# A change to a kernel

A Trainium2 kernel in raw Bass. Each change is traced through the code before it is run; then its result is given, and at the end why.

## The inputs

From the reference program:

~~~python
kernel_name = 'mk_adaln_d1_jaxref_r8_4675e3'
~~~

The reference program's inputs, by name, type and shape:

~~~text
L0_attn_x: float32 [16, 256, 128]
L0_attn_Wq: float32 [8, 128, 16]
L0_attn_bq: float32 [8, 16]
L0_attn_Wk: float32 [8, 128, 16]
L0_attn_bk: float32 [8, 16]
L0_attn_Wv: float32 [8, 128, 16]
L0_attn_bv: float32 [8, 16]
L0_attn_Wc2q: float32 [8, 16, 8]
L0_attn_bc2q: float32 [8, 8]
L0_attn_Wo: float32 [128, 128]
L0_attn_bo: float32 [128]
L0_attn_g1: float32 [128]
L0_attn_beta1: float32 [128]
L0_attn_g2: float32 [128]
L0_attn_beta2: float32 [128]
L0_attn_W1: float32 [128, 512]
L0_attn_b1: float32 [512]
L0_attn_Wm: float32 [512, 8]
L0_attn_bm: float32 [8]
L0_attn_Wqo: float32 [8, 512]
L0_attn_bqo: float32 [512]
L0_attn_W2: float32 [512, 128]
L0_attn_b2: float32 [128]
L0_ffn_W_exp: float32 [128, 512]
L0_ffn_b_exp: float32 [512]
L0_ffn_up_weights: float32 [9, 256, 2, 2]
L0_ffn_up_bias: float32 [512]
L0_ffn_down_weights: float32 [9, 256, 2, 2]
L0_ffn_W_con: float32 [512, 128]
L0_ffn_b_con: float32 [128]
L0_ffn_down_bias: float32 [128]
L0_c: float32 [16, 128]
L0_wmod: float32 [128, 768]
~~~

## The kernel

This version passes the check below. Parts that the changes do not touch are left out, as marked.

~~~python
from contextlib import ExitStack
import concourse.bass as bass
from concourse import mybir
F32 = mybir.dt.float32
F16 = mybir.dt.float16
ALU = mybir.AluOpType
ACT = mybir.ActivationFunctionType
AX = mybir.AxisListType
P = 128
B, S, D = 16, 256, 128
H, HD, NQ = 8, 16, 8
FF = 512
PB = 2
PAIRS = B // PB
TOK = PB * S
T = TOK // P
CH = FF // P
STAGES = 9
BLOCK_STAGES = 7
# ... lines 20 to 43 left out
LAST = {
# ... lines 45 to 47 left out
    "act": "T_f2 T_f3 P_e1/1 P_at/0 P_at/1 P_x1/0 P_x1/1 P_sin/0 P_sin/1 P_tanh/1 P_tanh/0 P_qe/0 "
           "P_qe/1 T_z/0 T_z/1 T_f0/0 T_f0/1 T_f1/0 T_f1/1 T_f2/0 T_f2/1 T_f3/0 T_f3/1",
    "dve": "P_o0/0 P_o1/1 P_u/0 P_u/1 P_x1/0 P_x1/1 T_out P_qm/0 P_rr/0 P_qm/1 P_rr/1 P_tanh/0 "
# ... lines 51 to 57 stand in the diff
A_sum A_agg A_var A_rstd A_xh A_tp h_ready A_qkmm A_qk1 A_qk2 A_n2 A_qk3 A_rn A_qn A_qmm q_ready A_kmm k_ready
A_vmm v_ready A_hi A_lo A_tq A_tk qf_ready kf_ready
fid_mm sin_done tile_read cw_mm exp_done av_done o_ready
P_tO P_rec P_at P_tat P_atF P_umm P_s1 P_g1 P_v1 P_r1 P_xh1 P_tx1 P_x1F P_qmm P_qm P_rr P_sin P_tanh P_qe
# ... lines 62 to 71 stand in the diff
        eng.wait_ge(sem, count)
def build(nc, a, out):
    ctx = ExitStack()
    with ctx:
        def sb(name, shape, dt=F32):
            return ctx.enter_context(nc.sbuf_tensor(name, shape, dt))
        def pb(name, shape, dt=F32):
            return ctx.enter_context(nc.psum_tensor(name, shape, dt))
        s = {name: ctx.enter_context(nc.semaphore(name)) for name in SEMS}
        ident = sb("ident", [P, P])
# ... lines 82 to 89 left out
        wup = sb("wup", [P, FF])
        wdn = sb("wdn", [P, CH, P])
        cols = sb("cols", [P, 14])
        bup = sb("bup", [P, CH])
# ... lines 94 to 98 left out
        BQ, BK, BV, BO, G1, BETA1, B1, UPB = 0, 1, 2, 3, 4, 5, 6, 10
# ... lines 100 to 103 left out
        rows = [sb(f"rows{i}", [P, PB, 4, D]) for i in range(2)]
# ... lines 105 to 135 left out
        sines = sb("sines", [P, 2, 1024])
# ... lines 137 to 139 left out
        at_T = sb("at_T", [P, T, D])
        at_F = sb("at_F", [P, TOK])
        xh1 = sb("xh1", [P, T, D])
        x1_F = sb("x1_F", [P, TOK])
# ... lines 144 to 150 left out
        vv = sb("vv", [P, T, D])
        xB = sb("xB", [P, T, D])
        x2 = sb("x2", [P, T, D])
        x2c = sb("x2c", [P, T, D])
        z = sb("z", [P, T, D])
        h2_F = sb("h2_F", [P, TOK])
        g_F = sb("g_F", [P, CH, TOK])
        o_T = sb("o_T", [P, T, D])
        score = [pb(f"score{i}", [P, 1024]) for i in range(2)]
        av = pb("av", [P, 512])
        ca_ = pb("chainA", [P, 512])
        cp_ = pb("chainP", [P, 512])
# ... lines 163 to 185 stand in the diff
        bcast1 = xh1[:, 3, :]
        sT = x2[:, 0, 0:B]
        wqT = x2[:, 1, :]
        wkT = x2[:, 2, :]
        blk = x2[:, 3, 0:64]
        bc2q_row = x2[:, 3, 64:128]
        wm = x2c[:, 0, 0:CH * NQ].rearrange("p (c q) -> p c q", c=CH)
# ... lines 193 to 200 left out
        vec16 = vv[0:B, :, :]
        b1_cols = o_T[:, :, :]
        one = sb("one", [1, 1])
# ... lines 204 to 206 left out
        head_mask = sb("head_mask", [P, H])
        wc2q = sb("wc2q", [P, NQ])
# ... lines 209 to 218 stand in the diff
        def batches(h):
            return range(PB) if h is None else range(h, h + 1)
        def tile_slice(h):
            return slice(0, T) if h is None else slice(2 * h, 2 * h + 2)
        def batch_slice(h):
            return slice(0, PB) if h is None else slice(h, h + 1)
# ... lines 225 to 245 left out
        def last_step(chain_p, chain_t, step):
            if "/" not in step:
                chain_t(step, PAIRS - 2, 0)
            else:
                step, h = step.split("/")
# ... lines 251 to 269 stand in the diff
            with eng.If(unmet > 0):
                with eng.Fori(0, PAIRS // 2) as i:
# ... lines 272 to 276 left out
        def _(sp):
            def load(dst, src, sem="w_first"):
                sp.dma_start(dst, src).then_inc(s[sem], 16)
            def rest(dst, src):
                load(dst, src, "w_rest")
            def x_load(dst, sem, n, at):
                sp.dma_start(dst[:, :, :], x_d[at]).then_inc(s[sem], 16)
# ... lines 284 to 291 left out
            at = 0
# ... lines 293 to 299 left out
            load(wc2q[:, :], a["L0_attn_Wc2q"].rearrange("h d q -> (h d) q"))
            load(bc2q_row, a["L0_attn_bc2q"].rearrange("h q -> (h q)").partition_broadcast(P))
            load(wv[:, :].rearrange("f (h d) -> f h d", h=H), a["L0_attn_Wv"].rearrange("h f d -> f h d"))
            for j, name in enumerate(("L0_attn_g2", "L0_attn_beta2", "L0_ffn_b_con", "L0_ffn_down_bias")):
                rest(vec16[:, j, :], a[name].partition_broadcast(B))
            rest(w1, a["L0_attn_W1"])
            rest(wm, a["L0_attn_Wm"].rearrange("(c k) q -> k c q", c=CH))
# ... lines 307 to 332 stand in the diff
                mod_in(n, base)
            def mod_in(n, base=0):
                need(sp, s["h_ready"], n)
                sp.dma_start(modA[:, :, :], mod_cols[:, bass.ds(PB * (n - base), PB), 0:3]).then_inc(s["modA_in"], 16)
            def prev_in(n, q, base=0):
                need(sp, s["P_xB"], n)
                x_load(x_p, "xp_in", n, n - base)
# ... lines 340 to 343 left out
            def modP_in(n, base=0):
                need(sp, s["T_h2"], n)
                sp.dma_start(modP[:, :, :], mod_cols[:, bass.ds(PB * (n - base), PB), 3:5]).then_inc(s["modP_in"], 16)
            def queries_out(n, q):
                sp.wait_ge(s["q_ready"], n + 1)
                for h in range(H):
                    at = 32 * (h % 4)
                    sp.dma_start(q_R[q][at:at + HD, h // 4, :], q_F[q][HD * h:HD * h + HD, :])\
                      .then_inc(s["qR_in"], 16)
            def keys_out(n, q):
                sp.wait_ge(s["k_ready"], n + 1)
                for h in range(H):
                    at = 32 * (h % 4)
                    sp.dma_start(k_R[q][at:at + HD, h // 4, :], k_F[HD * h:HD * h + HD, :])\
                      .then_inc(s["kR_in"], 16)
            def store(n, base=0):
                sp.wait_ge(s["T_out"], n + 1)
                sp.dma_start(out_d[n - base], o_T[:, :, :]).then_inc(s["stored"], 16)
            def body(n, q, prev, last, nxt):
                for step in PLAN["sp"].split():
# ... lines 364 to 370 left out
                        prev_in(n, q)
                    elif step == "queries" and nxt:
# ... lines 373 to 406 stand in the diff
                body(2 * i + 2, 0, True, True, True)
                body(2 * i + 3, 1, True, True, True)
# ... lines 409 to 412 left out
            for h in range(PB):
                sp.wait_ge(*due("T_out", PAIRS, h))
                sp.dma_start(out_d[PAIRS - 1][:, tile_slice(h), :], o_T[:, tile_slice(h), :])\
                  .then_inc(s["stored"] if h else s["L_stored"], 16)
            sp.wait_ge(s["L_stored"], 16)
            sp.wait_ge(s["stored"], 16 * (PAIRS + 1))
# ... lines 419 to 425 left out
            general_pass(sp, general, lambda: sp.wait_ge(s["stored"], 16 * (2 * PAIRS + 1)))
        @block.tensor
        def _(pe):
            mm = nc.tensor.matmul
            def transposes(bank, tiles, eye=ident, first=0):
                for t, tile in enumerate(tiles, first):
                    last = nc.tensor.transpose(bank[:, P * t:P * t + P], tile, eye[:, :])
                return last
            def first_products():
                pe.wait_ge(s["w_ident"], 4)
                pe.wait_ge(s["pr_silu"], 1)
                nc.tensor.transpose(cp_[:, 0:B], c_silu, ident[0:B, 0:B]).then_inc(s["pr_mm"], 1)
                chain_a("A_h", 0, 0)
                pe.wait_ge(s["pr_ev"], 1)
# ... lines 440 to 444 left out
                last.then_inc(s["pr_mm"], 1)
                pe.wait_ge(s["w_first"], 16 * FIRST_LOADS)
                transposes(cx_, [wq[:, :], wk[:, :]])
                nc.tensor.transpose(av[:, 0:14], vec_rows, ident[0:14, 0:14]).then_inc(s["pr_mm"], 1)
                pe.wait_ge(s["pr_ev"], 3)
                mm(score[0][:, 512:513], wo[:, :], cols[:, BV:BV + 1], start=True, stop=True)\
                        .then_inc(s["pr_mm"], 1)
                pe.wait_ge(s["pr_ev"], 5)
                mm(score[0][:, 0:64], wqT, blk, start=True, stop=True)
                mm(score[0][:, 64:128], wkT, blk, start=True, stop=True)
                mm(score[0][:, 128:192], bcasts, blk, start=True, stop=True)
                mm(score[0][:, 192:256], bcast1, blk, start=True, stop=True).then_inc(s["pr_mm"], 1)
            def rest_transposes():
                pe.wait_ge(s["w_rest"], 16 * REST_LOADS)
                transposes(cx_, [w1[:, P * c:P * c + P] for c in range(CH)]).then_inc(s["pr_mm"], 1)
                for c in range(CH):
# ... lines 461 to 469 stand in the diff
                    mm(av[:, 0:NQ], w1T[:, P * c:P * c + P], wm[:, c, :], start=c == 0, stop=c == CH - 1)
                for c in range(CH):
                    last = mm(av[:, NQ:2 * NQ], b1_cols[:, c, :], wm[:, c, :], start=c == 0, stop=c == CH - 1)
                last.then_inc(s["pr_mm"], 1)
                pe.wait_ge(s["pr_ev"], 8)
# ... lines 475 to 487 stand in the diff
                    need(pe, s["qf_ready"], n)
                    need(pe, s["T_g"], CH * (n - 2))
                    transposes(ca_, [xh[:, t, :] for t in range(T)]).then_inc(s["A_tp"], 1)
                elif step == "A_qk":
                    pe.wait_ge(s["h_ready"], n + 1)
                    if first(n):
                        pe.wait_ge(s["pr_ev"], 6)
# ... lines 495 to 497 left out
                elif step == "A_q":
                    pe.wait_ge(s["A_qk1"], n + 1)
                    mm(ca_[:, :], wq[:, :], h_F[q][:, :], start=True, stop=True).then_inc(s["A_qmm"], 1)
                elif step == "A_k":
                    pe.wait_ge(s["q_ready"], n + 1)
                    mm(ca_[:, :], wk[:, :], h_F[q][:, :], start=True, stop=True).then_inc(s["A_kmm"], 1)
# ... lines 504 to 508 left out
                elif step in ("A_tk", "A_tq"):
                    side = step == "A_tk"
                    pe.wait_ge(s["v_ready" if side else "kf_ready"], n + 1)
                    pe.wait_ge(s["A_lo"], 2 * n + 2 - side)
                    for g in range(2):
                        for t in range(T):
                            at = H * t + 4 * g
# ... lines 516 to 519 left out
            def chain_p(step, n, q, h=None):
                bank = bank_p(h)
# ... lines 522 to 569 left out
            def chain_t(step, n, q, h=None, alone=False):
                bank = bank_t(h)
# ... lines 572 to 597 left out
            def norm_rows(n, m):
# ... lines 599 to 603 left out
                for u in range(2):
                    for k in range(2):
                        c = H * (2 * (m // 4) + k) + 2 * (m % 4) + u
                        at = S * u + P * k
# ... lines 608 to 610 left out
            def shifts(n, q, m):
# ... lines 612 to 614 left out
                for u in range(2):
                    h = 2 * (m % 4) + u
                    for k in range(2):
                        at = 32 * (h % 4)
# ... lines 619 to 623 left out
            def cosines(n, q, m):
# ... lines 625 to 628 left out
                for k in range(2):
                    for u in range(2):
                        h = 2 * (m % 4) + u
                        at = 32 * (h % 4)
# ... lines 633 to 636 left out
            def dots(n, q, m, general=False):
# ... lines 638 to 644 left out
                for k in range(2):
                    for u in range(2):
                        h = 2 * (m % 4) + u
                        at = 512 * u + S * k
# ... lines 649 to 653 left out
                        else:
                            for i in range(2):
                                half = score[m % 2][:, at + P * i:at + P * i + P]
# ... lines 657 to 671 left out
            def body(n, q, prev, last, nxt, general=False):
# ... lines 673 to 685 left out
                for k in range(2 * TILES):
                    if k < TILES:
                        if general:
                            norm_rows(n, k)
                        cosines(n, q, k)
# ... lines 691 to 710 stand in the diff
                body(2 * i + 2, 0, True, True, True)
                body(2 * i + 3, 1, True, True, True)
            body(PAIRS - 2, 0, True, True, True)
            body(PAIRS - 1, 1, True, True, False)
            for step in LAST["pe"].split():
# ... lines 716 to 725 left out
            mm(av[0:1, 0:1], n_good[:, :], ones_col[:, :], start=True, stop=True).then_inc(s["flag_mm"], 1)
            general_pass(pe, general)
        @block.scalar
        def _(act):
            fn = nc.scalar.activation
            act.wait_ge(s["ones_ready"], 1)
            act.wait_ge(s["w_mod"], 16 * 2)
            fn(c_silu, c_sb, ACT.Silu).then_inc(s["pr_silu"], 1)
            def chain_a(step, n, q):
                if step == "A_h":
                    if first(n):
                        act.wait_ge(s["pr_mod"], 1)
# ... lines 738 to 741 left out
                    for b in range(PB):
                        src = ca_[:, S * b:S * b + S]
# ... lines 744 to 758 left out
                elif step in ("A_hk", "A_hq"):
                    side = int(step == "A_hk")
# ... lines 761 to 789 left out
            def chain_t(step, n, q, h=None, alone=False):
# ... lines 791 to 797 left out
                elif step != "T_out":
                    c = int(step[3])
                    act.wait_ge(*due("T_up", CH * n + c + 1, h, c + 1))
                    fn(g_F[:, c, toks(h)], bank_up(h, c, alone)[:, toks(h)], ACT.Gelu, bias=bup[:, c:c + 1])\
                        .then_inc(sem("T_g", h), 1)
            def body(n, q, prev, last, nxt, general=False):
# ... lines 804 to 817 left out
                for k in range(2 * TILES):
                    m = k % TILES
                    if k < TILES:
# ... lines 821 to 824 left out
                        need(act, s["tile_read"],
                             2 * TILES * n + m - 1 if m >= 2 else 2 * TILES * (n - 1) + m + TILES - 1)
                        fn(sines[:, m % 2, :], score[m % 2][:, :], ACT.Sin, scale=SIN_SCALE).then_inc(s["sin_done"], 1)
                    else:
# ... lines 829 to 834 stand in the diff
            body(1, 1, True, False, True)
            with act.Fori(0, (PAIRS - 4) // 2) as i:
# ... lines 837 to 840 left out
            for step in LAST["act"].split():
# ... lines 842 to 856 left out
        def _(dve):
# ... lines 858 to 868 left out
            def taken(n_mm):
                dve.wait_ge(s["pr_mm"], n_mm)
            def scalars():
                taken(1)
                v.tensor_copy(sT, cp_[:, 0:B]).then_inc(s["pr_ev"], 1)
# ... lines 874 to 878 left out
                v.tensor_copy(mod_cols[:, :, 1], score[1][:, B:2 * B]).then_inc(s["pr_ev"], 1)
                taken(3)
                v.tensor_copy(cols[:, :], av[:, 0:14]).then_inc(s["pr_ev"], 1)
                v.tensor_copy(x2[:, 1:3, :].rearrange("p a b -> p (a b)"), cx_[:, 0:256]).then_inc(s["pr_ev"], 1)
                dve.wait_ge(s["pr_ev"], 3)
# ... lines 884 to 886 left out
                v.tensor_tensor(blk.rearrange("p (h q) -> p h q", h=H), wc2q[:, :].unsqueeze(1).broadcast_to([P, H, NQ]),
                                head_mask[:, :].unsqueeze(2).broadcast_to([P, H, NQ]), ALU.mult)\
                    .then_inc(s["pr_ev"], 1)
                taken(4)
                v.tensor_tensor(rec[:, 0:1], score[0][:, 512:513], cols[:, BO:BO + 1], ALU.add).then_inc(s["pr_bo"], 1)
                dve.wait_ge(s["pr_bo"], 1)
                v.tensor_scalar(mod_cols[:, :, 2], mod_cols[:, :, 1], rec[:, 0:1], None, ALU.add)\
                        .then_inc(s["pr_mod"], 1)
                taken(5)
                v.tensor_copy(wqk[:, :], score[0][:, 0:P])
                v.tensor_tensor(bqk_row[:, :].rearrange("p (s c) -> p s c", s=2),
                                score[0][:, P:2 * P].rearrange("p (s c) -> p s c", s=2),
                                bc2q_row.unsqueeze(1).broadcast_to([P, 2, 64]), ALU.add).then_inc(s["pr_ev"], 1)
            def gates():
                dve.wait_ge(s["w_rest"], 16 * REST_LOADS)
                v.tensor_scalar(gate_s, gate, 0.0, 2.0, ALU.is_ge, ALU.mult)
                v.scalar_tensor_tensor(gate_rows[:, 0:2, :], gate, -1.0, gate, ALU.mult, ALU.max)
                v.tensor_tensor(vec16[:, 2, :], vec16[:, 2, :], vec16[:, 3, :], ALU.add).then_inc(s["pr_c"], 1)
                dve.wait_ge(s["pr_c"], 1)
                v.tensor_scalar(gate, gate_rows[:, 0:2, :], 0.25, None, ALU.max).then_inc(s["pr_c"], 1)
                dve.wait_ge(s["pr_c"], 2)
                v.scalar_tensor_tensor(gate_s, gate_s, -1.0, gate, ALU.add, ALU.mult).then_inc(s["pr_c"], 1)
                dve.wait_ge(s["pr_c"], 3)
                v.tensor_tensor(gate_rows[:, 0, :], gate_s[:, 0, :], vec16[:, 0, :], ALU.mult)
                v.tensor_tensor(gate_rows[:, 1, :], gate_s[:, 0, :], vec16[:, 1, :], ALU.mult)
                v.tensor_copy(gate_rows[:, 2, :], gate_s[:, 1, :])
                v.tensor_tensor(gate_rows[:, 3, :], gate_s[:, 1, :], vec16[:, 2, :], ALU.mult).then_inc(s["pr_rows"], 1)
            def rest_weights():
                for i in range(CH):
                    v.tensor_scalar(b1_cols[:, i, :], ident[:, :], 0.0, cols[:, B1 + i:B1 + i + 1], ALU.mult, ALU.add)
                taken(6)
# ... lines 918 to 954 stand in the diff
                for t in tiles_in(h):
                    last = v.bn_stats(stat[c][:, t, :], tiles[t])
# ... lines 957 to 962 left out
                v.tensor_tensor(mean, even, odd, ALU.add).then_inc(sem(sem_agg, h), 1)
                dve.wait_ge(*due(sem_agg, 3 * n + 1, h, 1))
                v.scalar_tensor_tensor(square, square, 0.25, square, ALU.mult, ALU.mult).then_inc(sem(sem_agg, h), 1)
                v.tensor_scalar(mean, mean, 0.5, None, ALU.mult).then_inc(sem(sem_agg, h), 1)
# ... lines 967 to 976 left out
            def chain_a(step, n, q):
# ... lines 978 to 984 left out
                elif step == "A_qk":
                    dve.wait_ge(s["A_qkmm"], n + 1)
                    need(dve, s["A_qn"], 2 * n)
                    v.tensor_tensor(qk[:, :, :, :], ca_[:, :].rearrange("p (t s c) -> p s t c", t=T, s=2),
                                    bqk_row[:, :].rearrange("p (s c) -> p s c", s=2).unsqueeze(2)
                                    .broadcast_to([P, 2, T, 64]), ALU.add).then_inc(s["A_qk1"], 1)
# ... lines 991 to 1001 left out
                elif step in ("A_lk", "A_lq"):
                    side = int(step == "A_lk")
# ... lines 1004 to 1014 left out
            def chain_p(step, n, q, h=None):
                bank, ts, bs, am = bank_p(h), tile_slice(h), batch_slice(h), amps(h)
# ... lines 1017 to 1108 left out
            def maxima(n, m):
# ... lines 1110 to 1116 left out
                v.tensor_scalar(top[:, :], shrink[:, 0:4], -1.0, None, ALU.mult).then_inc(s["G_neg"], 1)
            def body(n, q, prev, last, nxt, general=False):
# ... lines 1119 to 1129 left out
                if general:
                    v.tensor_tensor(norms[:, :], n2c[:, :], rn[:, :], ALU.mult).then_inc(s["G_norm"], 1)
                for k in range(2 * TILES):
# ... lines 1133 to 1137 left out
                    if k < TILES:
                        dve.wait_ge(s["sin_done"], TILES * n + m + 1)
                        need(dve, s["av_done"], 4 * n)
                        v.scalar_tensor_tensor(prob[:, m, :], sines[:, m % 2, :], 10.0, score[m % 2][:, :],
                                               ALU.add, ALU.mult).then_inc(s["tile_read"], 1)
                    else:
                        dve.wait_ge(s["cw_mm"], TILES * n + m + 1)
# ... lines 1145 to 1154 stand in the diff
                    scalars()
# ... lines 1156 to 1167 stand in the diff
                body(2 * i + 2, 0, True, True, True)
                body(2 * i + 3, 1, True, True, True)
            body(PAIRS - 2, 0, True, True, True)
            body(PAIRS - 1, 1, True, True, False)
            for step in LAST["dve"].split():
# ... lines 1173 to 1185 left out
            v.tensor_reduce(n_good[:, :], good[:, :], AX.X, ALU.add).then_inc(s["flag_sum"], 1)
            dve.wait_ge(s["flag_mm"], 1)
            v.tensor_scalar(flag[:, :], av[0:1, 0:1], 96.0 * P - 0.5, None, ALU.is_lt).then_inc(s["flag_ready"], 1)
            general_pass(dve, general)
        @block.gpsimd
        def _(pool):
            g = nc.gpsimd
            g.memset(ident[:, :], 0.0).then_inc(s["w_ident"], 1)
# ... lines 1194 to 1197 left out
            for eye in (ident, ident16):
                g.affine_select(out=eye[:, :], in_=eye[:, :], compare_op=ALU.not_equal, fill=1.0,
                                base=0, pattern=[[-1, P]], channel_multiplier=1).then_inc(s["w_ident"], 1)
            g.affine_select(out=head_mask[:, :], in_=head_mask[:, :], compare_op=ALU.is_ge, fill=0.0,
                            base=0, pattern=[[-HD, H]], channel_multiplier=1).then_inc(s["w_ident"], 1)
            pool.wait_ge(s["w_ident"], 6)
# ... lines 1204 to 1215 stand in the diff
                if step == "A_stats":
                    pool.wait_ge(s["A_var"], n + 1)
                    power(rstd["A"][:, :], var["A"][:, :], s["A_rstd"])
                elif step == "A_n2":
                    pool.wait_ge(s["A_qk3"], n + 1)
                    for side in (1, 0):
                        half = slice(32 * side, 32 * side + 32)
                        power(rn[:, half], n2c[:, half], s["A_rn"])
                        pool.wait_ge(s["A_rn"], 2 * n + 2 - side)
# ... lines 1225 to 1255 left out
            def body(n, q, prev, last, nxt, general=False):
# ... lines 1257 to 1264 left out
                        elif step[0] == "A" and nxt:
                            chain_a(step, n + 1, 1 - q)
# ... lines 1267 to 1283 stand in the diff
                body(2 * i + 2, 0, True, True, True)
                body(2 * i + 3, 1, True, True, True)
            body(PAIRS - 2, 0, True, True, True)
            body(PAIRS - 1, 1, True, True, False)
            for step in LAST["pool"].split():
# ... lines 1289 to 1317 left out
~~~

## The check

Each version is built for the chip and then run in the instruction-level simulator with its race detector on. The run must end, and the outputs must be finite and agree with the reference within bounds. A version can fail by a data race, a semaphore race, a deadlock, NaN or inf, wrong values, a read of memory that it has not written, or a refusal by the build. The simulator fills memory that was never written with NaN and refuses most reads of bytes that still belong to an earlier tile.

## Change 1, to the kernel above

~~~diff
--- before.py
+++ after.py
@@ -51,7 +51,7 @@
            "P_tanh/1 P_y/0 P_v/0 P_y/1 P_x2/0 P_v/1 P_x2/1 P_z/0 P_z/1 T_out/0 T_out/1",
     "pool": "P_o0/0 P_u/0 P_o1/1 P_u/1 P_y/0 P_y/1 P_x2/0 P_x2/1 P_z/0 P_z/1",
 }
-STAGE_SLOTS = "0 2 4 5 8 9 11"
+FOLD_SLOTS = "0 1 2 3 4 5 6 7"
 SEMS = """
 w_mod w_first w_rest w_zero w_ident w_mask ones_ready
 x_in modA_in modP_in xp_in rows_in kR_in qR_in stored
@@ -62,10 +62,10 @@
 P_tqe P_qeF P_ymm P_s2 P_g2 P_v2 P_r2d P_v P_vG P_xB P_x2 P_x2c P_s3 P_g3 P_v3 P_r3d P_z
 T_z T_h2 T_up T_g T_y T_yG T_out
 G_norm G_row G_shrink G_scaled G_done G_dots G_max G_neg flag_good flag_sum flag_mm flag_ready
-pr_c pr_silu pr_mm pr_ev pr_bo pr_mod pr_rows pr_done pr_pe
+pr_c pr_silu pr_mm pr_ev pr_bo pr_mod pr_rows pr_done
 LP_tat LP_atF LP_umm LP_sum LP_agg LP_var LP_rstd LP_xh1 LP_tx1 LP_x1F LP_qmm LP_qm LP_rr LP_sin LP_tanh LP_qe
 LP_tqe LP_qeF LP_ymm LP_v LP_xB LP_x2 LP_x2c LP_z L_stored LT_z LT_h2 LT_up LT_g LT_y LT_out
-b_row up_in0 up_in1 up_in2 dn_in0 dn_in1 bf_up bf_b bf_dn
+w_fold f_eye f_mats f_cols f_cross f_diag f_up f_y f_dn f_z f_bias f_mu f_md
 """.split()
 def need(eng, sem, count):
     if not isinstance(count, int) or count > 0:
@@ -163,23 +163,28 @@
         cx_ = pb("chainX", [P, 512])
         ca16 = ca_[:, :].bitcast(F16)
         rows_dram = nc.dram_tensor("gate_rows", [B, 4 * D], F32, kind="Internal").ap()
-        ring = sb("ring", [P, 3, 1024])
-        up_w = [ring[:, i, :] for i in range(3)]
-        dn_w = [g_F[:, 2 * i:2 * i + 2, :].rearrange("p a b -> p (a b)") for i in range(2)]
+        up_rows = sb("up_rows", [BLOCK_STAGES * CH, 2 * P])
+        dn_rows = sb("dn_rows", [BLOCK_STAGES * CH, 2 * P])
+        cross_rows = sb("cross_rows", [8, 4 * P])
+        pair_eye = sb("pair_eye", [P, P // 2])
+        up_cols = sb("up_cols", [P, 2, BLOCK_STAGES * CH])
+        dn_cols = sb("dn_cols", [P, 2, BLOCK_STAGES * CH])
+        cross_cols = sb("cross_cols", [P, 4, 2, 2, 2])
+        crossings = sb("crossings", [P, 2, CH * CH])
+        up_mats = [sb(f"up_mats{i}", [P, CH, P]) for i in range(2)]
+        dn_mats = [sb(f"dn_mats{i}", [P, CH, P]) for i in range(2)]
+        up_diag = sb("up_diag", [P, CH * CH, P])
+        dn_diag = g_F[:, :, :].rearrange("p c (a i) -> p (c a) i", i=P)
+        y_up = sb("y_up", [P, CH, P + 1])
+        z_dn = sb("z_dn", [P, CH, P])
+        wcon = sb("wcon", [P, CH * D])[:, :]
+        bias_parts = sb("bias_parts", [P, CH, CH])
+        bias_sum = sb("bias_sum", [P, CH])
         wmod = prob[:, 0, 0:6 * D]
         w1 = o_F[:, 0, :]
         w1T = o_F[:, 1, :]
-        wcon = sines[:, 0, 0:512]
-        wcon_t = x2[:, :, :].rearrange("p t d -> p (t d)")
         w2 = sines[:, 1, 0:512]
-        prod_up = h2_F[:, :], at_T[:, :, :].rearrange("p t d -> p (t d)")
         b_blocks = at_F[0:CH, 0:P]
-        bexp = x1_F[0:1, :]
-        b_w = [rows[1][0:CH, :, :, :].rearrange("p b r (h w) -> p (b r h w)", h=1).rearrange("p (j w) -> p j w", j=4),
-               sb("b_w", [CH, BLOCK_STAGES - 4, 2 * P])[:, :, :]]
-        prod_blocks = [sb(f"prod_blocks{i}", [CH, P]) for i in range(2)]
-        prod_dn = z[:, :, :].rearrange("p t d -> p (t d)"), xh1[:, :, :].rearrange("p t d -> p (t d)")
-        prod_b = [o_T[0:1, :, :].rearrange("p t d -> p (t d)"), vv[0:1, :, :].rearrange("p t d -> p (t d)")]
         c_sb = xh1[0:B, 0, :]
         c_silu = xh1[0:B, 1, :]
         bcasts = xh1[:, 2, :]
@@ -209,10 +214,8 @@
         x_d = a["L0_attn_x"].rearrange("b s d -> (b s) d").rearrange("(n t p) d -> n p t d", t=T, p=P)
         out_d = out.rearrange("b s d -> (b s) d").rearrange("(n t p) d -> n p t d", t=T, p=P)
         block = ctx.enter_context(nc.Block())
-        FIRST_LOADS, REST_LOADS = 14, 16
-        EARLY_STAGES = 3
-        *slots, FOLDED_AT = [int(k) for k in STAGE_SLOTS.split()]
-        STAGE_AT = {k: EARLY_STAGES + i for i, k in enumerate(slots)}
+        FIRST_LOADS, REST_LOADS, FOLD_LOADS = 14, 11, 7
+        FOLD_AT = {int(k): i for i, k in enumerate(FOLD_SLOTS.split())}
         FIRST = 0
         def tiles_in(h):
             return range(T) if h is None else range(2 * h, 2 * h + 2)
@@ -251,19 +254,26 @@
                 (chain_t if step[0] == "T" else chain_p)(step, PAIRS - 1, 1, int(h))
         def first(n):
             return isinstance(n, int) and n == FIRST
-        def pairs_of(x, st):
-            return x.rearrange("p (n c j) -> p n c j", c=2, j=st)
-        def products(op, y, w, prods, transposed, stage, step):
-            st = 2 ** stage
-            how = "p (n j c r) -> p r n c j" if transposed else "p (n j r c) -> p r n c j"
-            wv_ = w[0:y.shape[0], :].rearrange(how, j=st, r=2, c=2)
-            for r in range(2):
-                op.tensor_tensor(pairs_of(prods[r], st), pairs_of(y, st), wv_[:, r], ALU.mult).then_inc(step, 1)
-        def sums(op, y, prods, stage, step):
-            st = 2 ** stage
-            for r in range(2):
-                pv = pairs_of(prods[r], st)
-                op.tensor_tensor(pairs_of(y, st)[:, :, r, :], pv[:, :, 0, :], pv[:, :, 1, :], ALU.add).then_inc(step, 1)
+        def stage_mats_of(op, mats, cols_of, stage, up, made):
+            wide = [P, CH, 2, P // 2]
+            column = cols_of[:, :, CH * stage:CH * stage + CH]
+            if stage == (BLOCK_STAGES - 1 if up else 0):
+                how = "p b (v k) -> p b v k" if up else "p b (k v) -> p b k v"
+                eye, col = pair_eye[:, :].unsqueeze(1), column.rearrange("p v b -> p b v")
+                eye, col = (eye.unsqueeze(1), col.unsqueeze(3)) if up else (eye.unsqueeze(3), col.unsqueeze(2))
+                if not up:
+                    wide = [P, CH, P // 2, 2]
+                op.tensor_tensor(mats[:, :, :].rearrange(how, v=2), eye.broadcast_to(wide), col.broadcast_to(wide),
+                                 ALU.mult).then_inc(made, 1)
+                return
+            st = 2 ** (stage if up else stage - 1)
+            wide = [P, CH, P // (4 * st), st]
+            places = mats[:, :, :].rearrange("p b (a n v j) -> p a v b n j", a=2, v=2, j=st)
+            eyes = pair_eye[:, :].rearrange("p (n a j) -> p a n j", a=2, j=st)
+            for i in range(4):
+                last = op.tensor_tensor(places[:, i // 2, i % 2], eyes[:, i // 2].unsqueeze(1).broadcast_to(wide),
+                                        column[:, i % 2].unsqueeze(2).unsqueeze(3).broadcast_to(wide), ALU.mult)
+            last.then_inc(made, 1)
         def general_pass(eng, pair, after=None):
             eng.wait_ge(s["flag_ready"], 1)
             unmet = eng.value_load(flag[0:1, 0:1], min_val=0, max_val=1)
@@ -307,26 +317,16 @@
             rest(wqo[0:NQ, :], a["L0_attn_Wqo"])
             rest(wqo[NQ:NQ + 1, :], a["L0_attn_bqo"].rearrange("(a n) -> a n", a=1))
             rest(w2.rearrange("k (c f) -> k c f", c=CH), a["L0_attn_W2"].rearrange("(c k) f -> k c f", c=CH))
-            rest(wcon.rearrange("k (c f) -> k c f", c=CH), a["L0_ffn_W_con"].rearrange("(c k) f -> k c f", c=CH))
-            rest(wup[:, :], a["L0_ffn_W_exp"])
-            rest(b_blocks, a["L0_ffn_b_exp"].rearrange("(c n) -> c n", c=CH))
-            for tile, stages_ in ((b_w[0], slice(0, 4)), (b_w[1], slice(4, BLOCK_STAGES))):
-                rest(tile, a["L0_ffn_up_weights"][stages_].rearrange("j (c k) r i -> c j (k r i)", c=CH))
             rest(bm_row, a["L0_attn_bm"].partition_broadcast(P))
             sp.wait_ge(s["w_zero"], 1)
             rest(b2_rows[NQ:NQ + 1, :], a["L0_attn_b2"].rearrange("(a n) -> a n", a=1))
-            def up_in(j):
-                if j >= 3:
-                    sp.wait_ge(s["bf_up"], 4 * (j - 2))
-                    need(sp, s["bf_b"], 4 * (j - 2) if j - 3 >= BLOCK_STAGES else 0)
-                sp.dma_start(up_w[j % 3], a["L0_ffn_up_weights"][j].rearrange("k r c -> (k r c)").partition_broadcast(P))\
-                  .then_inc(s[f"up_in{j % 3}"], 16)
-            def dn_in(j):
-                if j >= 2:
-                    sp.wait_ge(s["bf_dn"], 4 * (j - 1))
-                src = a["L0_ffn_down_weights"][STAGES - 1 - j]
-                sp.dma_start(dn_w[j % 2], src.rearrange("k r c -> (k r c)").partition_broadcast(P))\
-                  .then_inc(s[f"dn_in{j % 2}"], 16)
+            for side, (tile, name) in enumerate(((up_rows, "L0_ffn_up_weights"), (dn_rows, "L0_ffn_down_weights"))):
+                load(tile[:, :], a[name][0:BLOCK_STAGES].rearrange("j (b k) r c -> (j b) (k r c)", b=CH), "w_fold")
+                load(cross_rows[4 * side:4 * side + 4, :],
+                     a[name][BLOCK_STAGES:STAGES].rearrange("j (n i) r c -> (j n) (i r c)", n=2), "w_fold")
+            load(wup[:, :], a["L0_ffn_W_exp"], "w_fold")
+            load(b_blocks, a["L0_ffn_b_exp"].rearrange("(c n) -> c n", c=CH), "w_fold")
+            load(wcon.rearrange("k (c f) -> k c f", c=CH), a["L0_ffn_W_con"].rearrange("(c k) f -> k c f", c=CH), "w_fold")
             def next_in(n, base=0):
                 need(sp, s["A_xh"], n)
                 x_load(x_a, "x_in", n, n - base)
@@ -373,34 +373,16 @@
                         queries_out(n + 1, 1 - q)
                     elif step == "keys" and nxt:
                         keys_out(n + 1, 1 - q)
-            up_in(0)
-            dn_in(0)
-            sp.wait_ge(s["pr_mod"], 1)
-            for j in (1, 2):
-                up_in(j)
-            dn_in(1)
             queries_out(0, 0)
             keys_out(0, 0)
+            sp.wait_ge(s["pr_mod"], 1)
             next_in(1)
             sp.wait_ge(s["pr_rows"], 1)
             sp.dma_start(rows_dram, gate_rows.rearrange("b r d -> b (r d)")).then_inc(s["stored"], 16)
-            up_in(3)
-            dn_in(2)
             sp.wait_ge(s["stored"], 16)
             prev_in(0, 0)
-            up_in(4)
-            dn_in(3)
-            for j in (5, 6, 7):
-                dn_in(j - 1)
-                up_in(j)
             queries_out(1, 1)
             keys_out(1, 1)
-            dn_in(7)
-            up_in(8)
-            sp.wait_ge(s["bf_b"], 4 * BLOCK_STAGES)
-            for c in range(CH):
-                sp.dma_start(bexp[:, P * c:P * c + P], b_blocks[c:c + 1, :]).then_inc(s["b_row"], 16)
-            dn_in(8)
             sp.wait_ge(s["pr_done"], 1)
             body(1, 1, True, False, True)
             with sp.Fori(0, (PAIRS - 4) // 2) as i:
@@ -461,9 +443,6 @@
                     last = nc.tensor.transpose(cp_[:, (NQ + 1) * c:(NQ + 1) * (c + 1)], wqo[:, P * c:P * c + P],
                                                ident[0:NQ + 1, 0:NQ + 1])
                 last.then_inc(s["pr_mm"], 1)
-                pe.wait_ge(s["pr_bo"], 1)
-                transposes(score[0][:, 512:1024], [wcon[:, P * c:P * c + P] for c in range(CH)])\
-                    .then_inc(s["pr_mm"], 1)
             def rest_products():
                 pe.wait_ge(s["pr_ev"], 7)
                 for c in range(CH):
@@ -475,13 +454,59 @@
                 for c in range(CH):
                     last = mm(score[1][0:NQ + 1, 0:D], wqoT[:, c, :], w2[:, D * c:D * c + D], start=c == 0, stop=c == CH - 1)
                 last.then_inc(s["pr_mm"], 1)
-            def folded():
-                pe.wait_ge(s["bf_dn"], 4 * STAGES)
-                transposes(cx_, [wcon_t[:, P * c:P * c + P] for c in range(CH)]).then_inc(s["pr_pe"], 1)
-                pe.wait_ge(s["bf_b"], 4 * STAGES)
+            def fold_columns():
+                pe.wait_ge(s["w_fold"], 16 * FOLD_LOADS)
+                rows_n = BLOCK_STAGES * CH
+                for bank, tile, up in ((cp_, up_rows, True), (av, dn_rows, False)):
+                    for r in range(2):
+                        for c in range(2):
+                            half, at = (c, r) if up else (r, c)
+                            mm(bank[64 * half:64 * half + 64, 64 + rows_n * at:64 + rows_n * (at + 1)],
+                               tile[:, :].rearrange("p (k w) -> p w k", w=4)[:, 2 * r + c],
+                               ident[0:rows_n, 0:rows_n], start=True, stop=True)
+                for i in range(4):
+                    nc.tensor.transpose(score[1][:, 256 + 8 * i:264 + 8 * i],
+                                        cross_rows[:, :].rearrange("p (i w) -> p w i", w=4)[:, i], ident[0:8, 0:8])
+                for half in range(2):
+                    last = mm(score[1][64 * half:64 * half + 64, 288:288 + CH],
+                              b_blocks.rearrange("c (k w) -> c w k", w=2)[:, half], ident[0:CH, 0:CH], start=True, stop=True)
+                last.then_inc(s["f_cols"], 1)
+                pe.wait_ge(s["pr_bo"], 1)
                 for c in range(CH):
-                    last = mm(cp_[:, 128 + c:129 + c], bexp[:, P * c:P * c + P], one[:, :], start=True, stop=True)
-                last.then_inc(s["pr_pe"], 1)
+                    for half in range(2):
+                        last = mm(score[0][64 * half:64 * half + 64, 512 + P * c:512 + P * c + P],
+                                  wup[:, P * c:P * c + P].rearrange("p (k w) -> p w k", w=2)[:, half], ident[:, :],
+                                  start=True, stop=True)
+                last.then_inc(s["f_cols"], 1)
+            def fold(i):
+                if i < BLOCK_STAGES:
+                    pe.wait_ge(s["f_mu"], i + 1)
+                    pe.wait_ge(s["f_y"], 2 + i)
+                    for c in range(CH):
+                        last = mm((cp_, cx_)[c // 2][:, (P + 1) * (c % 2):(P + 1) * (c % 2 + 1)],
+                                  up_mats[i % 2][:, c, :], y_up[:, c, :], start=True, stop=True)
+                    last.then_inc(s["f_up"], 1)
+                else:
+                    pe.wait_ge(s["f_diag"], 2)
+                    pe.wait_ge(s["f_y"], 2 + i)
+                    for r in range(CH):
+                        for c in range(CH):
+                            last = mm(cp_[:, P * r:P * r + P], y_up[:, c, 0:P], up_diag[:, CH * r + c, :],
+                                      start=c == 0, stop=c == CH - 1)
+                    last.then_inc(s["f_up"], 1)
+                if i == 0:
+                    pe.wait_ge(s["f_diag"], 1)
+                    for c in range(CH):
+                        for r in range(CH):
+                            last = mm(av[:, P * c:P * c + P], dn_diag[:, CH * r + c, :], wcon[:, P * r:P * r + P],
+                                      start=r == 0, stop=r == CH - 1)
+                else:
+                    pe.wait_ge(s["f_md"], i)
+                    pe.wait_ge(s["f_z"], i)
+                    for c in range(CH):
+                        last = mm(av[:, P * c:P * c + P], dn_mats[(i - 1) % 2][:, c, :],
+                                  z_dn[:, c, :], start=True, stop=True)
+                last.then_inc(s["f_dn"], 1)
             def chain_a(step, n, q):
                 if step == "A_h":
                     pe.wait_ge(s["A_xh"], n + 1)
@@ -691,20 +716,21 @@
                     else:
                         dots(n, q, k - TILES, general)
                     steps(k + 1)
-                    if first(n) and k == FOLDED_AT:
-                        folded()
+                    if first(n) and k in FOLD_AT:
+                        fold(FOLD_AT[k])
                 if first(n):
                     pe.wait_ge(s["pr_done"], 1)
-                    pe.wait_ge(s["bf_up"], 4 * STAGES)
+                    pe.wait_ge(s["f_z"], BLOCK_STAGES + 1)
             first_products()
             for step in A_STEPS:
                 if step == "A_q":
                     rest_transposes()
                 if step == "A_tk":
                     rest_products()
+                    fold_columns()
                 if step != "A_h":
                     chain_a(step, 0, 0)
-            pe.wait_ge(s["pr_ev"], 10)
+            pe.wait_ge(s["pr_ev"], 9)
             body(FIRST, 0, False, False, True)
             body(1, 1, True, False, True)
             with pe.Fori(0, (PAIRS - 4) // 2) as i:
@@ -829,6 +855,11 @@
                         act.wait_ge(s["tile_read"], 2 * TILES * n + TILES + m + 1)
                         fn(prob[:, m, :], prob[:, m, :], ACT.Exp, scale=0.05).then_inc(s["exp_done"], 1)
                     steps(k + 1)
+                    if first(n) and k in FOLD_AT:
+                        i = FOLD_AT[k]
+                        act.wait_ge(s["f_dn"], i + 1)
+                        folded = wdn if i == BLOCK_STAGES else z_dn
+                        fn(folded[:, :, :].rearrange("p c d -> p (c d)"), av[:, :], ACT.Copy).then_inc(s["f_z"], 1)
             for step in A_STEPS:
                 chain_a(step, 0, 0)
             body(FIRST, 0, False, False, True)
@@ -918,37 +949,54 @@
                 v.tensor_copy(w1T, cx_[:, :]).then_inc(s["pr_ev"], 1)
                 taken(7)
                 v.tensor_copy(wqoT.rearrange("p c q -> p (c q)"), cp_[:, 0:CH * (NQ + 1)]).then_inc(s["pr_ev"], 1)
+            def products_out():
                 taken(8)
-                v.tensor_copy(wcon_t, score[0][:, 512:1024]).then_inc(s["pr_ev"], 1)
-            def products_out():
-                taken(9)
                 v.tensor_copy(wfm[:, :], av[:, 0:NQ])
                 v.tensor_tensor(bfm_row[:, :], av[:, NQ:2 * NQ], bm_row, ALU.add)
-                taken(10)
+                taken(9)
                 dve.wait_ge(s["w_rest"], 16 * REST_LOADS)
                 v.tensor_tensor(wq2[:, :], score[1][0:NQ + 1, 0:D], b2_rows, ALU.add).then_inc(s["pr_ev"], 1)
-                dve.wait_ge(s["pr_ev"], 10)
-            def stage(j):
-                dve.wait_ge(s[f"dn_in{j % 2}"], 16 * (j // 2 + 1))
-                products(v, wcon_t, dn_w[j % 2], prod_dn, True, STAGES - 1 - j, s["bf_dn"])
-                if j < BLOCK_STAGES:
-                    b, b_prods, w = b_blocks, [x[:, :] for x in prod_blocks], b_w[j // 4][:, j % 4, :]
-                else:
-                    b, b_prods, w = bexp, prod_b, up_w[j % 3]
-                    dve.wait_ge(s[f"up_in{j % 3}"], 16 * (j // 3 + 1))
-                    dve.wait_ge(s["b_row"], 16 * CH)
-                products(v, b, w, b_prods, False, j, s["bf_b"])
-                dve.wait_ge(s["bf_dn"], 4 * j + 2)
-                sums(v, wcon_t, prod_dn, STAGES - 1 - j, s["bf_dn"])
-                dve.wait_ge(s["bf_b"], 4 * j + 2)
-                sums(v, b, b_prods, j, s["bf_b"])
-                dve.wait_ge(s["bf_dn"], 4 * j + 4)
-                dve.wait_ge(s["bf_b"], 4 * j + 4)
-            def folded():
-                dve.wait_ge(s["pr_pe"], 2)
-                v.tensor_copy(wdn[:, :, :].rearrange("p c d -> p (c d)"), cx_[:, :])
-                v.tensor_tensor(bup[:, :], cp_[:, 128:128 + CH], cols[:, UPB:UPB + CH], ALU.add)\
-                        .then_inc(s["pr_done"], 1)
+            def fold_columns():
+                dve.wait_ge(s["f_cols"], 1)
+                for bank, cols_of in ((cp_, up_cols), (av, dn_cols)):
+                    v.tensor_copy(cols_of[:, :, :].rearrange("p v w -> p (v w)"), bank[:, 64:64 + 2 * BLOCK_STAGES * CH])\
+                        .then_inc(s["f_mats"], 1)
+                v.tensor_copy(cross_cols[:, :, :, :, :].rearrange("p w s j n -> p (w s j n)"), score[1][:, 256:288])\
+                    .then_inc(s["f_cross"], 1)
+                v.tensor_copy(y_up[:, :, P], score[1][:, 288:288 + CH]).then_inc(s["f_y"], 1)
+                dve.wait_ge(s["f_cols"], 2)
+                v.tensor_copy(y_up[:, :, 0:P], score[0][:, 512:1024].rearrange("p (c f) -> p c f", c=CH))\
+                    .then_inc(s["f_y"], 1)
+                dve.wait_ge(s["f_cross"], 1)
+                for side in range(2):
+                    eighth = cross_cols[:, :, side, 1, :].rearrange("p (r c) n -> p r n c", c=2)
+                    seventh = cross_cols[:, :, side, 0, :].rearrange("p (r c) n -> p r n c", c=2)
+                    for r in range(2):
+                        out_ = crossings[:, side, 8 * r:8 * r + 8].rearrange("p (q c d) -> p q c d", q=2, c=2)
+                        v.tensor_tensor(out_, eighth[:, r].unsqueeze(3).broadcast_to([P, 2, 2, 2]),
+                                        seventh, ALU.mult).then_inc(s["f_cross"], 1)
+            def fold_diagonals():
+                dve.wait_ge(s["f_cross"], 5)
+                for side, diag in ((1, dn_diag), (0, up_diag[:, :, :])):
+                    v.tensor_tensor(diag, ident[:, :].unsqueeze(1).broadcast_to([P, CH * CH, P]),
+                                    crossings[:, side, :].unsqueeze(2).broadcast_to([P, CH * CH, P]), ALU.mult)\
+                        .then_inc(s["f_diag"], 1)
+            def fold(i):
+                dve.wait_ge(s["f_up"], i + 1)
+                if i < BLOCK_STAGES:
+                    for half in range(2):
+                        last = v.tensor_copy(y_up[:, 2 * half:2 * half + 2, :].rearrange("p c f -> p (c f)"),
+                                             (cp_, cx_)[half][:, 0:2 * (P + 1)])
+                    last.then_inc(s["f_y"], 1)
+                    return
+                dve.wait_ge(s["f_y"], 2 + i)
+                v.tensor_tensor(bias_parts[:, :, :], crossings[:, 0, :].rearrange("p (r c) -> p r c", c=CH),
+                                y_up[:, :, P].unsqueeze(1).broadcast_to([P, CH, CH]), ALU.mult).then_inc(s["f_bias"], 1)
+                v.tensor_copy(wup[:, :], cp_[:, :])
+                dve.wait_ge(s["f_bias"], 1)
+                v.tensor_reduce(bias_sum[:, :], bias_parts[:, :, :], AX.X, ALU.add).then_inc(s["f_bias"], 1)
+                dve.wait_ge(s["f_bias"], 2)
+                v.tensor_tensor(bup[:, :], bias_sum[:, :], cols[:, UPB:UPB + CH], ALU.add).then_inc(s["pr_done"], 1)
                 v.memset(spare[:, :], 1.0).then_inc(s["T_yG"], 1)
             def stats(c, n, tiles, sem_sum, sem_agg, sem_var, h=None):
                 ts = tile_slice(h)
@@ -1145,10 +1193,8 @@
                         v.scalar_tensor_tensor(prob[:, m, :], score[m % 2][:, :], 2.5, prob[:, m, :],
                                                ALU.mult, ALU.add).then_inc(s["tile_read"], 1)
                     steps(k + 1)
-                    if first(n) and k in STAGE_AT:
-                        stage(STAGE_AT[k])
-                    if first(n) and k == FOLDED_AT:
-                        folded()
+                    if first(n) and k in FOLD_AT:
+                        fold(FOLD_AT[k])
             for step in A_STEPS:
                 chain_a(step, 0, 0)
                 if step == "A_norm":
@@ -1156,12 +1202,10 @@
                 if step == "A_n2":
                     rest_weights()
                     gates()
-                    dve.wait_ge(s["pr_rows"], 1)
-                    stage(0)
                     products_out()
-                    stage(1)
-                if step == "A_tq":
-                    stage(2)
+                    fold_columns()
+                if step == "A_tk":
+                    fold_diagonals()
             body(FIRST, 0, False, False, True)
             body(1, 1, True, False, True)
             with dve.Fori(0, (PAIRS - 4) // 2) as i:
@@ -1204,12 +1248,15 @@
             g.affine_select(out=head_mask[:, :], in_=head_mask[:, :], compare_op=ALU.is_ge, fill=0.0,
                             base=HD - 1, pattern=[[HD, H]], channel_multiplier=-1).then_inc(s["w_mask"], 1)
             g.memset(b2_rows, 0.0).then_inc(s["w_zero"], 1)
-            def stage(j):
-                pool.wait_ge(s[f"up_in{j % 3}"], 16 * (j // 3 + 1))
-                products(g, wup[:, :], up_w[j % 3], prod_up, False, j, s["bf_up"])
-                pool.wait_ge(s["bf_up"], 4 * j + 2)
-                sums(g, wup[:, :], prod_up, j, s["bf_up"])
-                pool.wait_ge(s["bf_up"], 4 * j + 4)
+            def stage_mats(i):
+                if i == 0:
+                    pool.wait_ge(s["f_mats"], 2)
+                if i >= 2:
+                    pool.wait_ge(s["f_up"], i - 1)
+                stage_mats_of(g, up_mats[i % 2], up_cols, i, True, s["f_mu"])
+                if i >= 2:
+                    pool.wait_ge(s["f_dn"], i)
+                stage_mats_of(g, dn_mats[i % 2], dn_cols, BLOCK_STAGES - 1 - i, False, s["f_md"])
             def power(out_, in_, sem):
                 g.tensor_tensor(out_, in_, neg_half[:, 0:in_.shape[1]], ALU.pow).then_inc(sem, 1)
             def chain_a(step, n, q):
@@ -1267,17 +1314,16 @@
                 steps(0)
                 for k in range(2 * TILES):
                     steps(k + 1)
-                    if first(n) and k in STAGE_AT:
-                        stage(STAGE_AT[k])
+                    if first(n) and k in FOLD_AT and 2 <= FOLD_AT[k] + 2 < BLOCK_STAGES:
+                        stage_mats(FOLD_AT[k] + 2)
+            g.tensor_tensor(pair_eye[:, :], ident[:, 0:P // 2], ident[:, P // 2:P], ALU.add).then_inc(s["f_eye"], 1)
+            pool.wait_ge(s["f_eye"], 1)
             pool.wait_ge(s["w_zero"], 1)
             for step in A_STEPS:
                 chain_a(step, 0, 0)
-                if step == "A_stats":
-                    pool.wait_ge(s["w_rest"], 16 * REST_LOADS)
-                    stage(0)
                 if step == "A_tq":
-                    for j in range(1, EARLY_STAGES):
-                        stage(j)
+                    for i in range(2):
+                        stage_mats(i)
             body(FIRST, 0, False, False, True)
             body(1, 1, True, False, True)
             with pool.Fori(0, (PAIRS - 4) // 2) as i:
~~~

### Trace

1. The hunks, in order.
   - `STAGE_SLOTS` becomes `FOLD_SLOTS` (0 to 7). `pr_pe`, `b_row`, `up_in*`, `dn_in*` and `bf_*` go; `w_fold` and `f_*` come.
   - Buffers: `ring`, `b_w` and `prod_blocks` go. Row, column, matrix and diagonal tiles come, and `dn_diag` aliases `g_F`.
   - `REST_LOADS` goes from 16 to 11, `FOLD_LOADS` is 7, and `stage_mats_of` replaces `products` and `sums`.
   - SP: seven `w_fold` loads; the streamed stage loads are removed.
   - PE: `fold_columns` writes `cp_`, `av`, `score[1]` and the second bank of `score[0]`. `fold(i)` writes `cp_`, `cx_` and `av`.
   - ACT: copies `av` to `z_dn` or `wdn`.
   - DVE: `fold_columns`, `fold_diagonals`, `fold`; the last `pr_ev` count is 9.
   - Pool: `pair_eye` and `stage_mats`.

2. Load counts. Rest loses `wcon`, `wup`, `b_blocks` and two `b_w` loads: 16-5=11. Fold has two tiles per side (4) plus `wup`, `b_blocks` and `wcon`: 7. The row views fit: 7 stages x 4 blocks is 28 rows of 64x4=256 floats, and the cross rows are 4 per side of 128x4=512.

3. Space. The new tiles add 27,680 bytes per partition. The removed ones give back 12,288+3,072+1,024=16,384. Growth is 11,296 bytes, and the total cannot be formed because allocations are left out.

4. Old counters. `pr_ev` reaches 6 after `scalars`, 7 with `w1T`, 8 with `wqoT` and 9 with `wq2`. PE's final `pe.wait_ge(s["pr_ev"], 9)` agrees. `pr_mm` loses the `wcon` transpose, so the `av` products make 8 and the `score[1]` products 9. `taken(8)` and `taken(9)` agree.

5. Are the stage permutations right? For up, partition c*64+k holds input c of pair k. The column `(a n v j)` is a*64+n*2st+v*st+j, and the eye picks k=`(n a j)`. At st=1, pair k=2n+a writes output r at natural position 2k+r, which next needs half a and pair index 2n+r. The column is a*64+2n+r, so it matches. The last up stage uses `(v k)`, the natural order. Down: stage 6 has natural halves r*64+k. With st=32 its output goes to a*64+n*64+v*32+j, the next half and pair. Stage 0 ends in `(k v)`. The crossings index 8r+4q+2c+d is 4(2r+q)+(2c+d), equal to the `CH * r + c` that PE uses. The values close.

6. `fold` counters. `f_y` is 2 after `fold_columns` and gains one in each of folds 0 to 6, so fold 7 waits for 9 and gets it. Fold 0 needs `f_mu` 1. Fold 3 needs `f_mu` 4, `f_md` 3 and `f_z` 3. Pool's `stage_mats(i)` overwrites `dn_mats[i % 2]`, last read by fold i-1, and waits `f_dn` i, which is exactly that fold. `up_mats[i % 2]` was read by fold i-2 and is guarded by `f_up` i-1. Both reuses close.

7. Can Pool and PE wait on each other? At slot k Pool's `stage_mats(k+2)` waits `f_dn` k+2, from PE's fold k+1 in slot k+1, after PE's `steps(k+2)`. A circle needs a step there that depends on Pool's own `steps(k+2)`. The plan is left out, so nothing is shown either way.

8. `av` between fold 7 and the dots. ACT copies `av` to `wdn` at slot 7, before its first Exp at slot 8. The wait lines in `dots` are left out, but probabilities for the products come after that Exp, and the Trainium skill states that ScalarE is a strict FIFO. No fault is shown here.

9. `y_up` and `z_dn`. DVE rewrites `y_up` after `f_up` i+1 and ACT rewrites `z_dn` after `f_dn` i+1, each after PE's reads. `wup` is overwritten only in fold 7, long after its transposes. `pair_eye` is made after `w_ident` 6 and Pool waits `f_eye`. Pool touches no PSUM. Matmul outputs start at partition 0 or 64, both legal column tiles.

10. What orders PE's `fold_columns` behind DVE's evacuation? PE runs `rest_products`: the `av` products raise `pr_mm` to 8, it waits `pr_ev` 8, then the `score[1][0:NQ + 1, 0:D]` products raise `pr_mm` to 9. It goes straight into `fold_columns`, whose sole wait before its first writes is `pe.wait_ge(s["w_fold"], 16 * FOLD_LOADS)`. That is a DMA count and says nothing of DVE.
   - DVE, after `taken(8)`, runs `v.tensor_copy(wfm[:, :], av[:, 0:NQ])` and the `bfm_row` add from `av[:, NQ:2 * NQ]`.
   - After `taken(9)` it reads `score[1][0:NQ + 1, 0:D]` and only then raises `pr_ev` to 9.
   - PE meanwhile writes `bank[64 * half:..., 64+28*at:...]` with bank `av`, columns 64 to 119, then `score[1]` columns 256 to 291.

11. Do the bytes meet? `av` columns 0-15 against 64-119, and `score[1]` 0-127 against 256-291: no byte overlaps. The banks do: `av` is one 2 KiB bank, and `score[1]` columns 0-511 are one. The quadrants coincide too, since both halves write partitions 0-127. The Trainium skill's PSUM page says TensorE writing while VectorE reads one bank and quadrant raises `PSUM_COLLISION`, disjoint columns included, and that PSUM must be guarded by bank.

12. Does another wait close it? `pr_ev` 8 precedes both reads: it covers `wqoT`, hence `cp_`, but not `av` or `score[1]`. The wait on `pr_bo` comes after these writes and concerns `score[0]`. The wait for `pr_ev` 9 comes after all of `A_STEPS`. In the passing code PE's next writes after each of these handovers fell in another bank: `score[1]` after `av`, then the chain's own banks.

13. Weighing. The arithmetic, the load counts and the fold ring hold. The slot-order circle and the space total rest on unseen lines. The unordered pair is PE's write to `av` (then `score[1]`) against DVE's reads of the same bank, met in the prologue on every schedule. The forecast is a PSUM bank conflict there. The doubt is whether the detector judges it by bank or by bytes.

Verdict before the run: it fails with a data race (chance of passing: 38 in 100).

### Result

The version failed with a data race.

~~~text
PsumBankConflict: PSUM bank conflict (core 0): DVE READ(av) and the earlier PE WRITE(av) both use PSUM bank 4, partitions 0-31, and nothing orders them: the earlier instruction is PE instruction #55 and engine DVE is only synchronized with PE instructions through #45.
Prior Instruction I-560 :  PE Matmult out=[dt.float32@av_set+92:[[512, 64], [1, 28]]] in=[dt.float32@ident_set:[[128, 28], [1, 28]], dt.float32@dn_rows_set+1:[[256, 28], [4, 64]]] start_tensor_calc=True stop_tensor_calc=True tile_size=(32, 64) tile_position=(0, 0) 
Current Instruction I-4518 : DVE TensorCopy wait:S[pr_mm]>=8 out=[dt.float32@wfm_set:[[8, 128], [1, 8]]] in=[dt.float32@av_set:[[512, 128], [1, 8]]] 
~~~

## Trying a fix

Step 10 found this fault, and step 11 the shared bank: I-560 is PE's `fold_columns` write at `av` byte 92 of the pattern, and I-4518 is DVE's `wfm` read, synchronized only through PE #45 by `pr_mm` 8. PE needs `pr_ev` 9 first.

~~~diff
--- before.py
+++ after.py
@@ -456,4 +456,5 @@
                 last.then_inc(s["pr_mm"], 1)
             def fold_columns():
+                pe.wait_ge(s["pr_ev"], 9)
                 pe.wait_ge(s["w_fold"], 16 * FOLD_LOADS)
                 rows_n = BLOCK_STAGES * CH
@@ -731,5 +732,5 @@
                 if step != "A_h":
                     chain_a(step, 0, 0)
-            pe.wait_ge(s["pr_ev"], 9)
+            pe.wait_ge(s["f_y"], 2)
             body(FIRST, 0, False, False, True)
             body(1, 1, True, False, True)
~~~

`pr_ev` 9 follows DVE's reads of `av` and `score[1]` and needs only `pr_mm` 9, which PE has already raised, so no circle arises. Before `body`, `f_y` 2 follows every read of DVE's `fold_columns`, which `pr_ev` 9 did not cover; PE has already raised both `f_cols` counts. Pool's wait for `f_dn` against the left-out plan, and unseen users of `cx_` and `cp_`, remain the main risks. Chance of passing: 66 in 100.

The patched version passed the check.

The run confirms that the reported `av` conflict is gone; the patched version was not run on a chip. The patch cures the fault. It gives up PE's overlap of the `cp_` products with DVE's `products_out`. The `f_y` hunk was not tested alone.

"`av` byte 92" is false: 92 is an element, 64+28. "needs only `pr_mm` 9" omits DVE's `w_rest` wait. "every read" holds for PSUM reads: crossings follow `f_y` 2.

## Why change 1 failed

The deciding rule, on the Trainium skill's PSUM page, is ordering by bank and quadrant.

The original kernel has the same DVE reads. There no printed PE write to `av` or `score[1]` stands between `rest_products` and the wait for `pr_ev` 10, which DVE raises after those reads; some chain lines are left out.

A chip is exposed too: by the skill page, overlapping accesses raise `PSUM_COLLISION` and can return wrong data. Whether they overlap in time was not run.

The trace in hindsight. The forecast was right. Step 10 decided it, with step 11 turning disjoint columns into a shared bank and step 12 excluding `pr_ev` 8 and `pr_bo`.

The result settles step 13's doubt: the detector judges by bank. The failing run stopped before any report on the `score[1]` pair; in the patched version the same wait for `pr_ev` 9 orders it, since DVE raises that count with the `score[1]` read. Steps 3, 7 and 8 rested on left-out lines; the patched version keeps the same tiles and slot order and passed the check, so neither the space total nor the suspected circle made it fail.

To carry over. When new matmuls park results in spare columns of a PSUM bank, find the semaphore that proves the other engine has finished its last read of that bank and quadrant; disjoint columns do not order it, and here the DMA wait on `w_fold` does not either.
